# Order of the GpSimd per-iteration work (output seed, norm scale, residual seed) and the slot of the first attention normalisation on VectorE

A Trainium2 kernel in raw Bass, reviewed for correctness before it was run.

## The reference

~~~python
import numpy as np
import jax
import jax.numpy as jnp
def _softmax(x, axis=-1):
    return jax.nn.softmax(x, axis=axis)
def _gelu(x):
    return jax.nn.gelu(x, approximate=True)
def _silu(x):
    return jax.nn.silu(x)
def _sigmoid(x):
    return jax.nn.sigmoid(x)
def _layernorm(x, axis=-1, eps=1e-05):
    m = jnp.mean(x, axis=axis, keepdims=True)
    v = jnp.var(x, axis=axis, keepdims=True)
    return (x - m) / jnp.sqrt(v + eps)
def _scatter_add(tgt, idx, src, axis=0):
    return tgt.at[idx].add(src)
def _segment_sum(src, seg, n):
    return jax.ops.segment_sum(src, seg, n)
kernel_name = 'mk_macaron_d1_jaxref_r4_767e16'
def setup_inputs(seed: int=0):
    np.random.seed(seed)
    _w = jnp.asarray
    def _L0_attn_setup():
        import jax, jax.numpy as jnp
        import numpy as np
        EMBED = 256
        HEADS = 16
        key = jax.random.key(seed)
        ks = jax.random.split(key, 6)
        N, S = (1, 1024)
        half = EMBED // 2
        x = jax.random.normal(ks[0], (N, S, EMBED), dtype=jnp.float32)
        Wq = jax.random.normal(ks[1], (half, half), dtype=jnp.float32) * 0.02
        Wk = jax.random.normal(ks[2], (half, half), dtype=jnp.float32) * 0.02
        Wv = jax.random.normal(ks[3], (half, half), dtype=jnp.float32) * 0.02
        Wo = jax.random.normal(ks[4], (EMBED, half), dtype=jnp.float32) * 0.02
        bo = jnp.zeros((EMBED,), dtype=jnp.float32)
        return {'x': x, 'Wq': Wq, 'Wk': Wk, 'Wv': Wv, 'Wo': Wo, 'bo': bo}
    _L0_attn_in = _L0_attn_setup()
    def _L0_ffn_setup():
        import jax, jax.numpy as jnp
        import numpy as np
        B, N, D = (4, 512, 256)
        SPARSITY = 0.01
        key = jax.random.key(seed)
        k1, k2, k3 = jax.random.split(key, 3)
        x = jax.random.normal(k1, (B, N, D), dtype=jnp.float32)
        spatial = jax.random.normal(k2, (D, D), dtype=jnp.float32) * 0.02
        freq = jnp.fft.fft(spatial, axis=-1)
        k = int(D * SPARSITY)
        mag = jnp.abs(freq)
        kth = jax.lax.top_k(mag, k)[0][:, -1:]
        w_sparse = jnp.where(mag >= kth, freq, 0.0 + 0j)
        bias = jax.random.normal(k3, (D,), dtype=jnp.float32) * 0.01
        return {'x': x, 'w_freq_real': jnp.real(w_sparse).astype(jnp.float32), 'w_freq_imag': jnp.imag(w_sparse).astype(jnp.float32), 'bias': bias}
    _L0_ffn_in = _L0_ffn_setup()
    _d = {'L0_attn_x': _L0_attn_in['x'], 'L0_attn_Wq': _L0_attn_in['Wq'], 'L0_attn_Wk': _L0_attn_in['Wk'], 'L0_attn_Wv': _L0_attn_in['Wv'], 'L0_attn_Wo': _L0_attn_in['Wo'], 'L0_attn_bo': _L0_attn_in['bo'], 'L0_ffn_w_freq_real': _L0_ffn_in['w_freq_real'], 'L0_ffn_w_freq_imag': _L0_ffn_in['w_freq_imag'], 'L0_ffn_bias': _L0_ffn_in['bias']}
    _x0 = _d['L0_attn_x']
    _d['L0_attn_x'] = jax.random.normal(jax.random.fold_in(jax.random.key(seed), 1), (8, 512, 256), dtype=_x0.dtype)
    del _x0
    return _d
def reference(L0_attn_x, L0_attn_Wq, L0_attn_Wk, L0_attn_Wv, L0_attn_Wo, L0_attn_bo, L0_ffn_w_freq_real, L0_ffn_w_freq_imag, L0_ffn_bias):
    def _L0_attn_ref(x, Wq, Wk, Wv, Wo, bo):
        import jax, jax.numpy as jnp
        import numpy as np
        EMBED = 256
        HEADS = 16
        N, S, E = x.shape
        H = HEADS
        Dh = E // 2 // H
        scale = float(E // H) ** 0.5
        left = x[..., :E // 2]
        q = (left @ Wq.T).reshape(N, S, H, Dh)
        k = (left @ Wk.T).reshape(N, S, H, Dh)
        v = (left @ Wv.T).reshape(N, S, H, Dh)
        energy = jnp.einsum('nqhd,nkhd->nqkh', q, k)
        att = jax.nn.softmax(energy / scale, axis=2)
        out = jnp.einsum('nqkh,nkhd->nqhd', att, v)
        out = out.reshape(N, S, E // 2)
        return out @ Wo.T + bo
    def _L0_ffn_ref(x, w_freq_real, w_freq_imag, bias):
        import jax, jax.numpy as jnp
        import numpy as np
        B, N, D = (4, 512, 256)
        SPARSITY = 0.01
        w = jax.lax.complex(w_freq_real, w_freq_imag)
        x_freq = jnp.fft.fft(x, axis=-1)
        y_freq = jnp.einsum('bnd,do->bno', x_freq, w)
        y = jnp.real(jnp.fft.ifft(y_freq, axis=-1))
        return y + bias
    x = L0_attn_x
    x = x + 0.5 * _L0_ffn_ref(_layernorm(x, axis=-1), L0_ffn_w_freq_real, L0_ffn_w_freq_imag, L0_ffn_bias)
    x = x + _L0_attn_ref(_layernorm(x, axis=-1), L0_attn_Wq, L0_attn_Wk, L0_attn_Wv, L0_attn_Wo, L0_attn_bo)
    x = x + 0.5 * _L0_ffn_ref(_layernorm(x, axis=-1), L0_ffn_w_freq_real, L0_ffn_w_freq_imag, L0_ffn_bias)
    return x
_drawn_inputs = setup_inputs
def setup_inputs(seed=0):
    import zlib
    import numpy as np
    out = dict(_drawn_inputs(seed))
    spreads = {'L0_attn_bo': (0.0, 0.1)}
    factors = {'L0_attn_Wq': 8.0,
     'L0_attn_Wk': 8.0,
     'L0_attn_Wv': 8.0,
     'L0_attn_Wo': 8.0,
     'L0_ffn_bias': 6.884}
    for name, (base, spread) in spreads.items():
        noise = np.random.default_rng([zlib.crc32(name.encode()), seed]).standard_normal(out[name].shape)
        drawn = base * np.exp(spread * noise) if base else spread * noise
        out[name] = jnp.asarray(drawn.astype(out[name].dtype))
    for name, factor in factors.items():
        out[name] = (out[name] * factor).astype(out[name].dtype)
    return out
~~~

## The kernel before

This version passed the check below.

Parts that the change does not touch are left out, as marked.

~~~python
import concourse.bass as bass
from concourse import mybir
from contextlib import ExitStack
import math
F32 = mybir.dt.float32
F32R = mybir.dt.float32r
BF16 = mybir.dt.bfloat16
I32 = mybir.dt.int32
ALU = mybir.AluOpType
ACT = mybir.ActivationFunctionType
AX = mybir.AxisListType
B, S, E = 8, 512, 256
H, Dh = 16, 8
HD = H * Dh
P = 128
T = S // P
C = E // P
PARTS = 2
TERMS = PARTS * PARTS
ROWS = TERMS * Dh
LANES = P // ROWS
SLOTS = H // LANES
ROW_SIGNALS = 16 * 2 * PARTS * LANES
EPS = 1e-5
SCORE_SCALE = 1.0 / float(E // H) ** 0.5
SAFE_SCORE = 60.0
SAFE_PRODUCT = (SAFE_SCORE / SCORE_SCALE) ** 2 / 1.05
NORM_POWER = -0.5
QUADS = 16
PAIRS = 2 * QUADS
PRING = 4
SRING = 3
HALF = E // 2 + 1
COL = 32
DEN = 2 * Dh
LEFT, RIGHT = 0, 1
STEADY = {0: [("V_0", 1, RIGHT), ("F1_0a", 2, LEFT)], 1: [("F1_0", 2, LEFT), ("V_1", 1, RIGHT)],
# ... lines 38 to 43 left out
BEGIN = {0: [("LT", 1, LEFT)], 1: [("KT_0", 1, LEFT)], 2: [("KT_1", 1, LEFT)],
# ... lines 45 to 48 left out
END = {2: [("WO_0", -1, LEFT), ("WO_1", -1, RIGHT)], 3: [("WO_2", -1, LEFT), ("WO_3", -1, RIGHT)],
       9: [("F2_0a", -1, LEFT), ("F2_0", -1, LEFT)], 10: [("F2_1a", -1, LEFT)], 11: [("F2_1", -1, LEFT)],
       12: [("F2_2a", -1, LEFT), ("F2_2", -1, LEFT)], 13: [("F2_3a", -1, LEFT)], 14: [("F2_3", -1, LEFT)]}
GUARD_SLOT = 12
GUARD_STEPS = 4
PROLOGUE, EPILOGUE = -1, B
# ... lines 55 to 64 left out
ALL_JOBS = [(it, s, name, it + d, half) for it in range(PROLOGUE, EPILOGUE + 1)
            for s, jobs in sorted(slots_of(it).items()) for name, d, half in jobs]
HALF_OF = {(name, b): half for _, _, name, b, half in ALL_JOBS}
ORDER = [(it, s, name, b) for it, s, name, b, _ in ALL_JOBS if name[-1] != "a"]
INDEX = {(name, b): n for n, (_, _, name, b) in enumerate(ORDER)}
LAST_EARLY = INDEX["NT", 0]
LAST_AHEAD = INDEX["F1_3", 1]
READY = [(name, b) for _, _, name, b, _ in ALL_JOBS if not LAST_EARLY < INDEX[name.rstrip("a"), b] <= LAST_AHEAD]
def evac_count(name, b):
    return INDEX[name, b] + 1
def last_count(kind, b):
    return evac_count(kind if b == 0 else f"{kind}_1", b)
def ready_count(name, b):
    return READY.index((name, b)) + 1
# ... lines 79 to 91 left out
POWERS = [(-math.log(2.0)) ** k / math.factorial(k) for k in range(8)]
SLOT_MM = 3 * LANES
SLOT_TAKEN = 1 + LANES + 1 + 2 * LANES
SLOT_ALONE = 2 * LANES + len(POWERS) + 3
TILE_MM = SLOTS * SLOT_MM + 2
TILE_TAKEN = SLOTS * SLOT_TAKEN + 2
EXACT_MM = T * TILE_MM
EXACT_TAKEN = T * TILE_TAKEN
EXACT_ALONE = T * SLOTS * SLOT_ALONE
WHOLE = float(3 << 22) + 127.0
def build_macaron(nc, x, x_t, wq_t, wk_t, wv_t, wo_rows, bo, w_re, w_im, bias, cos_var, sin_tab, ident_in,
# ... lines 103 to 106 left out
    q_scr = nc.dram_tensor("q_scr", [PARTS, Dh, H, S], F32, kind="Internal").ap()
    k_scr = nc.dram_tensor("k_scr", [H, Dh, PARTS, S], F32, kind="Internal").ap()
    left_scr = nc.dram_tensor("left_scr", [P // 32, 32, HD // 32, T * 32], F32, kind="Internal").ap()
    x2_scr = nc.dram_tensor("x2_scr", [P // 32, 32, E // 32, T * 32], F32, kind="Internal").ap()
    ctx = ExitStack()
    with ctx:
        def sb(name, shape, dt=F32):
            return ctx.enter_context(nc.sbuf_tensor(name, shape, dt))
        def sem(name):
            return ctx.enter_context(nc.semaphore(name))
# ... lines 117 to 154 left out
        QS = [sb(f"QS{i}", [P, SLOTS, S]) for i in range(2)]
        KS = [sb(f"KS{i}", [P, SLOTS, S]) for i in range(2)]
        VS = [sb(f"VS{i}", [P, T, H, COL]) for i in range(2)]
# ... lines 158 to 179 left out
        scores = [ctx.enter_context(nc.psum_tensor(f"scores{i}", [P, 2, S], F32)) for i in range(SRING)]
        ot = ctx.enter_context(nc.psum_tensor("ot", [P, S], F32))
        misc = ctx.enter_context(nc.psum_tensor("misc", [P, S], F32))
# ... lines 183 to 277 left out
        def _(sp):
            def load_x(b):
                wait(sp, evacuated, evac_count("F1_3", b - 2) if b >= 2 else 0)
                sp.dma_start(x_in[b % 2][:, :, :].rearrange("p t e -> p (t e)"), x_v[b]).then_inc(x_loaded[b % 2], 16)
                sp.dma_start(xT_in[b % 2][:, :, :], xt_v[b]).then_inc(xt_loaded[b % 2], 16)
# ... lines 283 to 309 left out
                store_q(sp)
            def q_in(b, lanes):
                sp.wait_ge(q_stored, 16 * (b + 1))
                for lane in lanes:
                    q_rows(sp, b % 2, slice(0, SLOTS), lane, rows_loaded)
            def x2_through(b):
                sp.wait_ge(x2_turned, b + 1)
                wait(sp, xT_loaded, 16 * b)
                sp.dma_start(x2_scr.rearrange("g f k s -> (g f) (k s)"),
                             x2_blocks[:, :, :, :].rearrange("p k t s -> p (k t s)")).then_inc(x2_stored, 16)
            def xT_in_from(b):
                wait(sp, evacuated, evac_count("F2_3", b - 1) if b else 0)
                sp.wait_ge(x2_stored, 16 * (b + 1))
                sp.dma_start(xT[:, :, :, :, :].rearrange("p c g t s -> p c g (t s)"),
                             x2_scr.rearrange("g f (k c) s -> (f k) c g s", c=C)).then_inc(xT_loaded, 16)
            def left_through(b):
                sp.wait_ge(left_turned, b - 1)
                wait(sp, left_loaded, 16 * (b - 2))
                sp.dma_start(left_scr.rearrange("g f k s -> (g f) (k s)"),
                             left_blocks[:, :, :, :].rearrange("p k t s -> p (k t s)")).then_inc(left_stored, 16)
            def leftT_in(b):
                for kind in ("V", "QT"):
                    sp.wait_ge(evacuated, last_count(kind, b - 1))
                sp.wait_ge(left_stored, 16 * (b - 1))
                sp.dma_start(leftT[:, :].rearrange("p (g s) -> p g s", g=P // 32),
                             left_scr.rearrange("g f k s -> (f k) g s")).then_inc(left_loaded, 16)
            def store_out(b, i):
                sp.wait_ge(evacuated, evac_count(f"F2_{2 * i + 1}", b))
                sp.dma_start(out_v[b][:, 2 * i * E:2 * (i + 1) * E],
                             x_out[:, 2 * i:2 * i + 2, :].rearrange("p t e -> p (t e)")).then_inc(out_stored, 16)
            def store_last_out(b):
                for t in range(T):
                    sp.wait_ge(evacuated, evac_count(f"F2_{t}", b))
                    sp.dma_start(out_v[b][:, t * E:(t + 1) * E], x_out[:, t, :]).then_inc(out_stored, 16)
            sp.dma_start(wre_sb[:, :, :], w_re.rearrange("(c p) e -> p c e", p=P)).then_inc(re_loaded, 16)
            sp.dma_start(wim_sb[:, :, :], w_im.rearrange("(c p) e -> p c e", p=P)).then_inc(im_loaded, 16)
            load_x(0)
            sp.dma_start(x_in[1][:, :, :].rearrange("p t e -> p (t e)"), x_v[1]).then_inc(x_loaded[1], 16)
            sp.dma_start(ident[:, :], ident_in).then_inc(ident_loaded, 16)
            sp.dma_start(wk_sb[:, :], wk_t).then_inc(small_loaded, 16)
            sp.dma_start(wq_sb[:, :], wq_t).then_inc(small_loaded, 16)
            sp.dma_start(head_ones[:, :], head_ones_in).then_inc(small_loaded, 16)
            sp.dma_start(wv_sb[:, :], wv_t).then_inc(small_loaded, 16)
            sp.dma_start(xT_in[1][:, :, :], xt_v[1]).then_inc(xt_loaded[1], 16)
            sp.dma_start(bo_sb[:, :], bo.partition_broadcast(P)).then_inc(late_loaded, 16)
            sp.dma_start(wo_sb[:, :], wo_rows).then_inc(late_loaded, 16)
            load_x(2)
            first_rows()
            for it in range(B):
                if it == 0:
                    k_out(1)
                if it + 1 < B:
                    k_in(it + 1)
                if it >= 1:
                    x2_through(it - 1)
                    xT_in_from(it - 1)
                if it >= 1 and it + 3 < B:
                    load_x(it + 3)
                if it + 1 < B:
                    q_out(it + 1)
                if it == 0:
                    load_x(3)
                if it + 2 < B:
                    left_through(it + 2)
                if it + 1 < B:
                    q_in(it + 1, range(0, 2))
                if it + 2 < B:
                    leftT_in(it + 2)
                if it + 1 < B:
                    q_in(it + 1, range(2, LANES))
                if it >= 1:
                    store_out(it - 1, 0)
                if it + 2 < B:
                    k_out(it + 2)
                if it >= 1:
                    store_out(it - 1, 1)
            store_last_out(B - 1)
            sp.wait_ge(out_stored, 32 * (B - 1) + 16 * T)
        @block.gpsimd
        def _(pool):
            nc.gpsimd.memset(power[:, :], NORM_POWER).then_inc(consts_set, 1)
            for i in range(2):
                nc.gpsimd.memset(VS[i][:, :, :, :], 0.0).then_inc(consts_set, 1)
            nc.gpsimd.memset(v_slot[:, :, :, Dh:2 * Dh], 1.0).then_inc(v_ones, 1)
            pool.wait_ge(consts_set, 3)
            for i in range(2):
                for par in range(2):
                    nc.gpsimd.memset(VS[i][:, :, par::2, DEN + Dh * par:DEN + Dh * (par + 1)], 1.0).then_inc(consts_set, 1)
            def rstd_of(k, count, tiles=slice(0, T)):
                to = rstd[k][(count - 1) % len(rstd[k])]
                pool.wait_ge(mv_done[k], count)
                nc.gpsimd.tensor_scalar(veps[k][:, tiles], mv[k][:, tiles, 1], EPS, None, ALU.add).then_inc(veps_done[k], 1)
                pool.wait_ge(veps_done[k], count)
                nc.gpsimd.tensor_tensor(to[:, tiles], veps[k][:, tiles], power[:, tiles], ALU.pow).then_inc(rstd_done[k], 1)
            def add_row(dst, src, row, done, tiles=slice(0, T)):
                nc.gpsimd.tensor_tensor(dst[:, tiles, :], src[:, tiles, :],
                                        row[:, :].unsqueeze(1).to_broadcast([P, tiles.stop - tiles.start, E]),
                                        ALU.add).then_inc(done, 1)
            def square(parts, sq, step, b):
                pool.wait_ge(step, 2 * (b + 1))
                nc.gpsimd.tensor_tensor(sq[:, :], parts[:, 0, :], parts[:, 0, :], ALU.mult).then_inc(sq_done, 1)
            def add_rows(dst, src, row, done):
                nc.gpsimd.tensor_tensor(dst[:, 0:2, :], src[:, 0:2, :], row[:, :].unsqueeze(1).to_broadcast([P, 2, E]), ALU.add)
                add_row(dst, src, row, done, slice(2, T))
            def end_of(b):
                wait(pool, out_stored, 32 * b)
                add_rows(x_out, x2, half_bias, x2b_done)
            def begin_x2(b):
                pool.wait_ge(evacuated, evac_count("F1_3", b))
                pool.wait_ge(guarded, b + 1)
                if b >= 1:
                    pool.wait_ge(x2_turned, b)
                    pool.wait_ge(x2b_done, b)
                add_rows(x2, x1[b % 3], bo_sb, x2_begun)
            def next_x(b):
                rstd_of(0, b + 1)
                add_rows(x_in[b % 2], x_in[b % 2], half_bias, xb_done)
            pool.wait_ge(bias_set, 1)
            pool.wait_ge(x_loaded[0], 16)
            add_row(x1[0], x_in[0], half_bias, early_biased, slice(0, 2))
            rstd_of(0, 1)
            add_row(x1[0], x_in[0], half_bias, xb_done, slice(2, T))
            pool.wait_ge(x_loaded[1], 16)
            add_rows(x1[1], x_in[1], half_bias, xb_done)
            rstd_of(1, 1)
            rstd_of(0, 2)
            square(kp, sq_k, kp_step, 0)
            square(qp, sq_q, qp_step, 0)
            rstd_of(1, 2)
            pool.wait_ge(late_loaded, 32)
            begin_x2(0)
            next_x(2)
            square(kp, sq_k, kp_step, 1)
            square(qp, sq_q, qp_step, 1)
            rstd_of(1, 3)
            next_x(3)
            square(kp, sq_k, kp_step, 2)
            for it in range(1, B):
                rstd_of(2, it)
                if it + 2 < B:
                    rstd_of(1, it + 3)
                end_of(it - 1)
                if it + 1 < B:
                    square(qp, sq_q, qp_step, it + 1)
                begin_x2(it)
                if it + 3 < B:
                    next_x(it + 3)
                if it + 2 < B:
                    square(kp, sq_k, kp_step, it + 2)
            pool.wait_ge(out_stored, 32 * (B - 1))
            for i in range(2):
                pool.wait_ge(evacuated, evac_count(f"WO_{2 * i + 1}", B - 1))
                add_row(x_out, x2, half_bias, x2b_done, slice(2 * i, 2 * i + 2))
                rstd_of(2, B + i, slice(2 * i, 2 * i + 2))
        @block.scalar
        def _(act):
            act.dma_start(cos_var_sb[:, :, :], cos_var.rearrange("(c p) e -> p c e", p=P)).then_inc(re_loaded, 16)
            act.dma_start(sin_sb[:, :, :], sin_tab.rearrange("(c p) e -> p c e", p=P)).then_inc(im_loaded, 16)
            act.dma_start(bias_raw[:, :], bias.partition_broadcast(P)).then_inc(bias_loaded, 16)
            act.wait_ge(waking_set, 1)
            nc.scalar.activation(probs[0][:, 0, 0:32], waking[:, 0:32], ACT.Exp, scale=SCORE_SCALE)
            for piece, bank, copy in ((1, scores[0][:, 0], even[0]), (3, scores[1][:, 0], even[1])):
                act.wait_ge(ffn_mm, piece)
                nc.scalar.copy(copy[:, :, :], half_bank(bank)).then_inc(ffn_copied, 1)
            act.wait_ge(bias_loaded, 16)
            nc.scalar.mul(half_bias[:, :], bias_raw[:, :], 0.5).then_inc(bias_set, 1)
            for piece, bank, copy in ((5, scores[0][:, 0], even[2]), (6, scores[0][:, 1], odd)):
                act.wait_ge(ffn_mm, piece)
                nc.scalar.mul(copy[:, :, :], half_bank(bank), 0.5 / E).then_inc(ffn_copied, 1)
            act.wait_ge(misc_ready, ready_count("QT", 0))
            nc.scalar.copy(qp[:, 0, :].bitcast(F32R), bank_of("QT", 0)).then_inc(qp_step, 2)
            act.wait_ge(evacuated, evac_count("QT", 0))
            store_q(act)
            act.wait_ge(k_stored, 16)
            for lane in range(2, LANES):
                k_rows(act, 0, slice(0, 1), lane, first_rows_in)
            act.wait_ge(q_stored, 16)
            for lane in range(2, LANES):
                q_rows(act, 0, slice(0, 1), lane, first_rows_in)
            for lane in range(2, LANES):
                k_rows(act, 0, slice(1, SLOTS), lane, second_rows_in)
            for u in range(PAIRS * B):
                act.wait_ge(scores_ready, u // 2 + 1)
                wait(act, quad_done, (u - PRING) // 2 + 1)
                nc.scalar.activation(probs[u % PRING][:, :, :], scores[u % SRING][:, :, :], ACT.Exp,
                                     scale=SCORE_SCALE).then_inc(exp_done, 1)
            for i in range(2):
                act.wait_ge(lastT_ready, i + 1)
                nc.scalar.copy(xT[:, :, :, 2 * i:2 * i + 2, :].rearrange("p c g t s -> p (c g) (t s)"),
                               scores[0][:, i, :].rearrange("p (k s) -> p k s", s=2 * 32)).then_inc(lastT_copied, 1)
        @block.tensor
        def _(pe):
            mm = nc.tensor.matmul
            def spectral(bank, lhsT, rhs, step=1):
                for m in range(C):
                    cols = slice(m, None, C) if step == C else slice(m * P, (m + 1) * P)
                    for c in range(C):
                        last = mm(bank[:, m * HALF:(m + 1) * HALF], lhsT[:, c, cols], rhs[:, c, :],
                                  start=c == 0, stop=c == C - 1)
                last.then_inc(ffn_mm, 1)
            def keep_awake(n, bank=scores[1][:, 1, :]):
                for _ in range(n):
                    mm(bank, waking[:, 0:P], waking[:, :], start=True, stop=True)
            pe.wait_ge(waking_set, 1)
            keep_awake(9)
            pe.wait_ge(re_loaded, 32)
            spectral(scores[0][:, 0], wre_sb, cos_var_sb)
            pe.wait_ge(im_loaded, 32)
            spectral(scores[0][:, 1], wim_sb, sin_sb)
            spectral(scores[1][:, 0], wim_sb, cos_var_sb)
            spectral(scores[1][:, 1], wre_sb, sin_sb)
            def transpose_x2(bank, i):
                into = bank.rearrange("p (c g t s) -> p c g t s", c=C, t=2, s=32)
                for t in range(2):
                    for c in range(C):
                        last = nc.tensor.transpose(into[:, c, :, t, :], x2[:, 2 * i + t, c::C], ident[:, :])
                return last
            def by_columns(dst, terms, parts=None):
                for c in range(len(terms)) if parts is None else parts:
                    weights, rhs = terms[c]
                    for j in range(P // COL):
                        last = mm(dst[COL * j:COL * (j + 1), :], weights(j), rhs, start=c == 0, stop=c == len(terms) - 1)
                return last
            def columns_of(ap, first=0):
                return lambda j: ap[:, first + COL * j:first + COL * (j + 1)]
            def job(name, b):
                n, half = INDEX[name.rstrip("a"), b], half_of(name, b)
                bank = bank_of(name, b)
                if n <= LAST_EARLY:
                    wait(pe, evacuated, n - 3)
                elif n > LAST_AHEAD and not (b == B - 1 and name[:2] in ("WO", "F2")):
                    it, s = slot_of(name, b)
                    pe.wait_ge(evacuated, count_of_slots_to(it, s - 1))
                parts = None
                if name[0] == "F" and (name.rstrip("a") + "a", b) in HALF_OF:
                    parts = [0] if name[-1] == "a" else [1]
                kind, i = name[:2], int(name.rstrip("a")[-1]) if "_" in name else 0
                if kind == "F1":
                    pe.wait_ge(xt_loaded[b % 2], 16 * (b // 2 + 1))
                    last = by_columns(half, [(columns_of(xT_in[b % 2][:, c, :], i * P), half_ffn[:, c, :])
                                             for c in range(C)], parts)
                elif kind == "F2":
                    if b == B - 1:
                        pe.wait_ge(lastT_copied, i // 2 + 1)
                    else:
                        pe.wait_ge(xT_loaded, 16 * (b + 1))
                    last = by_columns(half, [(lambda j, c=c: xT[:, c, j, i, :], half_ffn[:, c, :]) for c in range(C)], parts)
                elif kind == "WO":
                    wait(pe, otn_ready, b + 1)
                    tokens = otn[:, :].rearrange("p (g t s) -> p g t s", g=P // 32, t=T)
# ... lines 560 to 564 left out
                elif kind in ("QT", "KT"):
                    if b < 2:
                        pe.wait_ge(evacuated, evac_count("LT", b))
                    else:
                        pe.wait_ge(left_loaded, 16 * (b - 1))
# ... lines 570 to 586 left out
                elif name == "NT":
                    pe.wait_ge(evacuated, evac_count("N", b))
                    last = mm(half[0:1, 0:P], norms[:, :], ident[:, :], start=True, stop=True)
                if LAST_EARLY < n <= LAST_AHEAD:
# ... lines 591 to 676 left out
            keep_awake(8)
            guard(0, evac_count("NT", 0))
            keep_awake(20)
            pe.wait_ge(consts_set, 7)
# ... lines 681 to 695 left out
            def last_transposes(i):
                pe.wait_ge(evacuated, evac_count(f"WO_{2 * i + 1}", B - 1))
                transpose_x2(scores[0][:, i, :], i).then_inc(lastT_ready, 1)
            for t in range(T):
                job(f"WO_{t}", B - 1)
            for i in range(2):
                last_transposes(i)
# ... lines 703 to 705 left out
        def _(dve):
# ... lines 707 to 731 left out
            def turn_x2(b, i):
                dve.wait_ge(evacuated, evac_count(f"WO_{2 * i + 1}", b))
                wait(dve, x2_stored, 16 * b)
                last = nc.vector.transpose(x2_blocks[:, :, 2 * i:2 * i + 2, :],
# ... lines 736 to 847 left out
                    heads = VS[b % 2][:, :, :, :].rearrange("p t (g j r) c -> p t g j r c", g=2, j=LANES, r=2)
                    with dve.Fori(0, T) as t:
                        with dve.Fori(0, 2) as g:
                            with dve.Fori(0, 2) as r:
                                slot = g * 2 + r
                                ready = EXACT_MM * b + t * TILE_MM + slot * SLOT_MM
                                done = EXACT_TAKEN * b + t * TILE_TAKEN + slot * SLOT_TAKEN
                                alone = EXACT_ALONE * b + t * (SLOTS * SLOT_ALONE) + slot * SLOT_ALONE
                                nc.vector.tensor_copy(q_tile[:, :].rearrange("p (g s) -> p g s", s=32).bitcast(F32R),
                                                      queries[:, bass.ds(slot, 1), :, bass.ds(t, 1), :].rearrange("p o g a s -> p (o g a) s").bitcast(F32R))
                                nc.vector.tensor_copy(k_slot[:, :].bitcast(F32R),
                                                      KS[b % 2][:, bass.ds(slot, 1), :].rearrange("p o s -> p (o s)").bitcast(F32R))
                                for kt in range(T):
                                    last = nc.vector.tensor_copy(
                                        v_slot[:, kt, :, 0:Dh],
                                        heads[:, kt, bass.ds(g, 1), :, bass.ds(r, 1), bass.ds(r * Dh, Dh)].rearrange("p a j b d -> p (a j b) d"))
                                last.then_inc(exact_taken, 1)
                                for j in range(LANES):
                                    dve.wait_ge(exact_ready, ready + 1 + j)
                                    nc.vector.tensor_reduce(top[:, :], misc[:, :], AX.X, ALU.max).then_inc(exact_step, 1)
                                    dve.wait_ge(exact_step, alone + 1 + j)
                                    nc.vector.tensor_scalar(below[:, j, :], misc[:, :], top[:, 0:1], None,
                                                            ALU.subtract).then_inc(exact_taken, 1)
                                dve.wait_ge(exact_taken, done + 1 + LANES)
                                exponentials(alone + LANES)
                                for j in range(LANES):
                                    dve.wait_ge(exact_ready, ready + 1 + LANES + 2 * j)
                                    nc.vector.tensor_copy(exactT[:, :], misc[:, :]).then_inc(exact_taken, 1)
                                    dve.wait_ge(exact_ready, ready + 2 + LANES + 2 * j)
                                    nc.vector.reciprocal(share[:, :], misc[:, Dh:2 * Dh]).then_inc(exact_step, 1)
                                    dve.wait_ge(exact_step, alone + LANES + len(POWERS) + 3 + 1 + j)
                                    nc.vector.tensor_tensor(attn[:, bass.ds(slot * Dh + COL * j, Dh)], misc[:, 0:Dh], share[:, :],
                                                            ALU.mult).then_inc(exact_taken, 1)
                        ready = EXACT_MM * b + t * TILE_MM + SLOTS * SLOT_MM
                        dve.wait_ge(exact_ready, ready + 1)
                        nc.vector.tensor_copy(attnT[:, :], misc[:, 0:P]).then_inc(exact_taken, 1)
                        dve.wait_ge(exact_ready, ready + 2)
                        row = x1[b % 3][:, bass.ds(t, 1), :].rearrange("p o e -> p (o e)")
                        nc.vector.tensor_tensor(row, misc[:, 0:E], row, ALU.add).then_inc(exact_taken, 1)
                    nc.vector.memset(QS[b % 2][:, :, :].bitcast(I32), 0)
                    for r in range(2):
                        last = nc.vector.memset(VS[b % 2][:, :, r::2, Dh * r:Dh * (r + 1)].bitcast(I32), 0)
                    last.then_inc(guarded, 1)
                with dve.Else():
                    dve.sem_inc(exact_step, EXACT_ALONE)
                    dve.sem_inc(exact_taken, EXACT_TAKEN)
                    dve.sem_inc(guarded, 1)
            def run_jobs(it, s):
                for name, b in evacuated_at(it, s):
                    evacuate(name, b)
                for name, b in evacuated_at(it, s):
                    kind, i = name[:2], int(name[-1]) if "_" in name else 0
                    if kind == "F1":
                        for t in ([i - 1] if i else []) + ([i] if i == T - 1 else []):
                            dve.wait_ge(evacuated, evac_count(f"F1_{t}", b))
                            norm_stats(1, x1[b % 3], t, t == T - 1)
                        if i == T - 1:
                            norm_moments(1, b + 1)
                    elif kind == "WO" and i % 2:
                        turn_x2(b, i // 2)
            def last_jobs():
                b = B - 1
                for i in range(2):
                    tiles = range(2 * i, 2 * i + 2)
                    for t in tiles:
                        evacuate(f"WO_{t}", b)
                    dve.wait_ge(evacuated, evac_count(f"WO_{2 * i + 1}", b))
                    for t in tiles:
                        norm_stats(2, x2, t, t == tiles[-1])
                    norm_moments(2, b + 1 + i, tiles)
                for t in range(T):
                    evacuate(f"F2_{t}", b)
            def fold(dst, cosines, sines, low, high, pieces, copies):
                dve.wait_ge(ffn_mm, pieces)
                dve.wait_ge(ffn_copied, copies)
                nc.vector.tensor_tensor(dst[:, :, 0:HALF], cosines[:, :, :], sines, low).then_inc(ffn_summed, 1)
                nc.vector.tensor_tensor(dst[:, :, HALF:E], cosines[:, :, HALF - 2:0:-1], sines[:, :, HALF - 2:0:-1],
                                        high).then_inc(ffn_summed, 1)
            nc.vector.memset(waking[:, :].bitcast(I32), 0).then_inc(waking_set, 1)
            fold(are_t, even[0], half_bank(scores[0][:, 1]), ALU.add, ALU.subtract, 2, 1)
            norm0_stats(0, range(0, 2))
            dve.wait_ge(ffn_mm, 3)
            nc.vector.memset(cos_var_sb[0:1, 0, :], 1.0).then_inc(row0_set, 1)
            fold(aim_t, even[1], half_bank(scores[1][:, 1]), ALU.subtract, ALU.add, 4, 2)
            norm0_stats(0, range(2, T))
            norm_moments(0, 1)
            fold(half_ffn, even[2], odd[:, :, :], ALU.subtract, ALU.add, 6, 4)
            for s in range(T):
                run_jobs(PROLOGUE, s)
            norm0_stats(1)
            left_half(0)
            norm_moments(0, 2)
            for s in range(T, T + 6):
                run_jobs(PROLOGUE, s)
            guard(0)
            for s in range(T + 6, 2 * T + 6):
                run_jobs(PROLOGUE, s)
            left_half(1)
            for it in range(B):
                for s in range(QUADS):
                    run_jobs(it, s)
                    if s == 7:
                        take_values(it, 0)
                    if s == 15:
                        take_values(it, 1)
                    if s == 14:
                        normalize(it, 0)
                    if s == 0 and it >= 1:
                        normalize(it - 1, 1)
                    if it >= 1:
                        if s == 4:
                            for t in range(2):
                                norm_stats(2, x2, t, False)
                        if s == 5:
                            for t in range(2, T):
                                norm_stats(2, x2, t, t == T - 1)
                            norm_moments(2, it)
                    else:
                        if s == 0:
                            norm0_stats(2, range(0, 2))
                        if s == 1:
                            norm0_stats(2, range(2, T))
                            norm_moments(0, 3)
                    if it + 2 < B:
                        if s == 8:
                            left_half(it + 2, range(0, 2 if it else T))
                        if s == 9 and it:
                            left_half(it + 2, range(2, T))
                        if s == (9 if it else 8):
                            turn_left(it + 2)
                    if it + 3 < B:
                        if s == 11:
                            norm0_stats(it + 3, range(0, 2))
                        if s == 13:
                            norm0_stats(it + 3, range(2, T))
                            norm_moments(0, it + 4)
                    if s == GUARD_SLOT and it + 1 < B:
                        guard(it + 1)
            normalize(B - 1, 1)
            last_jobs()
def kernel(L0_attn_x, L0_attn_Wq, L0_attn_Wk, L0_attn_Wv, L0_attn_Wo, L0_attn_bo,
           L0_ffn_w_freq_real, L0_ffn_w_freq_imag, L0_ffn_bias):
    import numpy as np
    import concourse.bacc as bacc
    from concourse.bass_utils import run_bass_kernel_spmd
    wo_rows = np.zeros((P, E), np.float32)
    wo = np.asarray(L0_attn_Wo)
    for h in range(H):
        g, j, par = h // 8, (h % 8) // 2, h % 2
        r = COL * j + DEN * g + Dh * par
        wo_rows[r:r + Dh, :] = wo[:, h * Dh:(h + 1) * Dh].T
    angle = 2.0 * np.pi * (np.outer(np.arange(E), np.arange(HALF)) % E) / E
    heads = np.empty(H, np.int64)
    for h in range(H):
        lane, slot = place(h)
        heads[SLOTS * lane + slot] = h
    by_head = (heads[:, None] * Dh + np.arange(Dh)[None, :]).ravel()
    by_dim = (heads[None, :] * Dh + np.arange(Dh)[:, None]).ravel()
    head_ones = np.zeros((P, 2, 32), np.float32)
    head_ones[np.arange(P), 0, np.arange(P) // Dh] = 1.0
    head_ones[np.arange(P), 1, np.arange(P) % H] = 1.0
    x_t = np.asarray(L0_attn_x).reshape(B, P, T, E).transpose(0, 3, 2, 1).reshape(B, E, S)
    cos_var = np.cos(angle).astype(np.float32)
    cos_var[0] = 0.0
    import ml_dtypes
    arrays = {
        "x": np.ascontiguousarray(L0_attn_x),
        "x_t": np.ascontiguousarray(x_t),
        "wq_t": np.ascontiguousarray(np.asarray(L0_attn_Wq)[by_dim].T),
        "wk_t": np.ascontiguousarray(np.asarray(L0_attn_Wk)[by_head].T),
        "wv_t": np.ascontiguousarray(np.asarray(L0_attn_Wv).T),
        "wo_rows": wo_rows,
        "bo": np.ascontiguousarray(L0_attn_bo),
        "w_re": np.ascontiguousarray(L0_ffn_w_freq_real),
        "w_im": np.ascontiguousarray(L0_ffn_w_freq_imag),
        "bias": np.ascontiguousarray(L0_ffn_bias),
        "cos_var": cos_var,
        "sin_tab": np.sin(angle).astype(np.float32),
        "ident_in": np.eye(P, dtype=np.float32),
        "head_ones_in": head_ones.astype(ml_dtypes.bfloat16),
    }
    nc = bacc.Bacc("TRN2", target_bir_lowering=False, num_devices=1)
    args = [nc.dram_tensor(n, a.shape, mybir.dt.from_np(a.dtype), kind="ExternalInput").ap()
            for n, a in arrays.items()]
    out = nc.dram_tensor("out", (B, S, E), F32, kind="ExternalOutput").ap()
    build_macaron(nc, *args, out)
    r = run_bass_kernel_spmd(nc, [arrays], core_ids=[0])
    return r.results[0]["out"]
~~~

## The change

The change shortens the chain between one sequence's output projection and the next residual. GpSimd now seeds `x_out` from `x2` as soon as the `WO` evacuations are done, computes the third norm's scale, and then starts the next `x2` at once. The scale for the attention norm and the squares follow after that. VectorE normalises the first half of the attention output two slots earlier, in slot 12, which takes work away from the end of the iteration.

~~~diff
--- before.py
+++ after.py
@@ -411,8 +411,9 @@
             def add_rows(dst, src, row, done):
                 nc.gpsimd.tensor_tensor(dst[:, 0:2, :], src[:, 0:2, :], row[:, :].unsqueeze(1).to_broadcast([P, 2, E]), ALU.add)
                 add_row(dst, src, row, done, slice(2, T))
             def end_of(b):
+                pool.wait_ge(evacuated, evac_count(f"WO_{T - 1}", b))
                 wait(pool, out_stored, 32 * b)
                 add_rows(x_out, x2, half_bias, x2b_done)
             def begin_x2(b):
                 pool.wait_ge(evacuated, evac_count("F1_3", b))
@@ -444,15 +445,15 @@
             rstd_of(1, 3)
             next_x(3)
             square(kp, sq_k, kp_step, 2)
             for it in range(1, B):
+                end_of(it - 1)
                 rstd_of(2, it)
+                begin_x2(it)
                 if it + 2 < B:
                     rstd_of(1, it + 3)
-                end_of(it - 1)
                 if it + 1 < B:
                     square(qp, sq_q, qp_step, it + 1)
-                begin_x2(it)
                 if it + 3 < B:
                     next_x(it + 3)
                 if it + 2 < B:
                     square(kp, sq_k, kp_step, it + 2)
@@ -949,9 +950,9 @@
                     if s == 7:
                         take_values(it, 0)
                     if s == 15:
                         take_values(it, 1)
-                    if s == 14:
+                    if s == 12:
                         normalize(it, 0)
                     if s == 0 and it >= 1:
                         normalize(it - 1, 1)
                     if it >= 1:
~~~

## The check

The check is the build for the chip, then a run in the instruction-level simulator with its race detector on. The run must end, and the outputs must be finite and agree with the reference within bounds. The ways it can end:

A. it passes
B. a data race: two accesses to the same memory (SBUF, PSUM or DRAM) that nothing orders, a PSUM bank conflict among them
C. a semaphore race: a wait that different increments can meet, or an increment or clear that is not ordered with a wait and can change what the wait sees
D. deadlock or hang: instructions wait on each other for ever, whether the build finds the cycle, the simulator stops, or the run times out
E. NaN or inf turns up in an output or on the way
F. wrong values: finite, but they differ from the reference by more than the check allows
G. a read of memory that was never written or still holds another tile's data, or an access out of bounds
H. the build refuses the kernel: no space, an operand or instruction that the hardware rules do not allow, or a check of the builder such as low-precision accumulation
I. the chip stops the program with an error

## The review, before the run

**GpSimd, `end_of(it-1)` now first.** It reads `x2` and writes `x_out`. Until now `rstd_of(2, it)` stood in front of it, and its `mv_done[2]` wait implied that every `WO` evacuation had finished. The move drops that cover. The new line `pool.wait_ge(evacuated, evac_count(f"WO_{T - 1}", b))` replaces it with b = it-1. `turn_x2` and the tail of the GpSimd program use the same kind of count before reading `x2`, so it does mean that `x2` is complete. `norm_stats` and `turn_x2` may run beside it, but they only read.

**`x_out` reuse.** `wait(pool, out_stored, 32 * b)` with b = it-1 covers both stores of sequences 0..it-2. A store of sequence it-1 cannot fill the count early. It needs the `F2` evacuations, which need the seeded `x_out` that this very call produces. Earlier `F2` writes are ordered through the stores.

**`begin_x2(it)` moved ahead of `rstd_of(1, it+3)` and the q square.** It overwrites `x2`, which has these earlier users:
- `norm_stats(2, x2, …)`, covered because `rstd_of(2, it)` still precedes it and waits `mv_done[2] >= it`.
- `turn_x2`, covered by `x2_turned >= it`.
- GpSimd's own read in `end_of`, covered by `x2b_done >= it`. That is exactly the count after the calls for 0..it-1.

Its input `x1[it % 3]` is covered by `F1_3` and by `guarded >= it+1`. Neither tensor needs the waits it no longer inherits, `mv_done[1] >= it+3` and `qp_step` among them. `F2` works on the seeded `x_out`. The old placement could already overwrite `x2` early in the `F2` phase.

**Deadlock, traced at trip `it`.**
- The `WO` evacuations of it-1 need `otn`, plus `x2_begun` from the previous GpSimd trip. VectorE's own norm statistics at slots 4 and 5 put them by about slot 5.
- `out_stored >= 32*(it-1)` comes from SP's previous trip, whose inputs are also previous-trip work.
- `guarded >= it+1` comes from `guard(it)` at slot 12 of trip it-1.
- `F1_3` of `it` dates from trip it-2.
- `x2_turned` needs `x2_stored >= 16*(it-1)`, again from SP's previous trip.

So GpSimd reaches `rstd_of(1, it+3)` without needing VectorE past roughly slot 5. `left_half(it+2)` at slot 8 may wait longer, but no cycle forms. `rstd_of(2, it)` is needed only by `F2` later in the trip.

**Counts.** Each call still runs once per trip. The shared `sq_done` keeps its q/k order, because only other work moved around the two `square` calls. `veps`, `mv` and `rstd` of each k keep their order. Their calls inherit the same waits as before or more.

**VectorE, `normalize(it, 0)` at slot 12.** Its input comes from `take_values(it, 0)` at slot 7, still earlier on the same engine. `take_values(it, 1)` stays at slot 15, so a shared buffer is not overwritten early. `otn` is read by the `WO` matmuls of it-1. VectorE has waited for and evacuated those by slot 5, so a later VectorE write of `otn` is ordered after them.

Within slot 12 it now runs before `guard(it + 1)` instead of after. The guard's visible exact branch touches the tensors of it+1, the bank `misc` and its own scratch.

The body of `normalize` is not shown. `normalize(B - 1, 1)` follows `take_values(B-1, 1)` directly, so its own waits must already order it without help from intervening work.

**Boundaries.** `WO_3` exists in `INDEX` for b = 0..B-2, and the last trip uses END slots 2 and 3. The tail for B-1 is unchanged. Shapes, dtypes, memory and arithmetic are unchanged, so H, G and numerics have little room.

**Least trusted place.** The hidden body of `normalize`, in case a scratch tensor or step count depends on its place relative to the guard or the slot 13 statistics. Next is `begin_x2` losing its inherited waits.

Chances: A 0.88, B 0.04, C 0.01, D 0.03, E 0.005, F 0.02, G 0.005, H 0.005, I 0.005.

Forecast: A

## The result

The version passed the check. It also gave the right result on a Trainium2 chip.

## An earlier try

An earlier version of this change failed with a data race:

~~~text
RaceCondition: Single-core race (core 0)
WRITE(x2) without proper synchronization with prior op READ(x2) which is DVE instruction #145, but this WRITE is only synchronized with DVE instructions through #142.
Prior Instruction I-6039 : DVE BNStats out=[dt.float32@stats2_set:[[24, 128], [1, 6]]] in=[dt.float32@x2_set:[[1024, 128], [1, 256]]] 
Current Instruction I-472 :  PL TensorTensor wait:S[x2b_done]>=1 out=[dt.float32@x2_set:[[1024, 128], [1, 512]]] in=[dt.float32@x1_1_set:[[1024, 128], [1, 512]], dt.float32@bo_sb_set:[[256, 128], [0, 2], [1, 256]]] op=AluOpType.add 
~~~

From that version to this one:

~~~diff
--- before.py
+++ after.py
@@ -441,20 +441,20 @@
             begin_x2(0)
             next_x(2)
             square(kp, sq_k, kp_step, 1)
             square(qp, sq_q, qp_step, 1)
             rstd_of(1, 3)
             next_x(3)
             square(kp, sq_k, kp_step, 2)
             for it in range(1, B):
                 end_of(it - 1)
+                rstd_of(2, it)
                 begin_x2(it)
-                rstd_of(2, it)
                 if it + 2 < B:
                     rstd_of(1, it + 3)
                 if it + 1 < B:
                     square(qp, sq_q, qp_step, it + 1)
                 if it + 3 < B:
                     next_x(it + 3)
                 if it + 2 < B:
                     square(kp, sq_k, kp_step, it + 2)
             pool.wait_ge(out_stored, 32 * (B - 1))
~~~

## Which parts matter

Each of these was run through the same check:

- the change without its part at lines 415 to 415 (from `wait(pool, out_stored, 32 * b)`) of the kernel before: failed with a data race ("RaceCondition: Single-core race (core 0) / WRITE(x2) without proper synchronization with prior op READ(x2) which is Pool instruction #43, but this WRITE is only synchronized with Pool instructions through #41. / Prior Instruction I-465 :  PL TensorTensor out=[dt.float32@x_out_set:[[1024, 128], [1, 512]]] in=[dt.float32@x2_set:[[1024, 128], [1, 512]], dt.float32@half_bias_set:[[256, 128], [0, 2], [1, 256]]] op=AluOpType.add ")
- the change without its part at lines 448 to 454 (from `rstd_of(2, it)`) of the kernel before: passed the check
- the change without its part at lines 953 to 953 (from `if s == 14:`) of the kernel before: passed the check

## Why

The riskiest part is GpSimd's use of `x2`. It is read by `end_of`, by VectorE's statistics and by VectorE's turning, and then overwritten by `begin_x2`. Two slips in this area were run, and both ended in a data race.

**`end_of` reading `x2`.** In the kernel before, `rstd_of(2, it)` stood in front of `end_of(it - 1)`. Its `mv_done[2]` wait held GpSimd until VectorE had finished its statistics on `x2`, which come after the `WO` evacuations. The new order puts `end_of(it - 1)` first, so that cover is gone.

`wait(pool, out_stored, 32 * b)` does not replace it. It counts stores of earlier sequences, two of 16 each, and for b = 0 it asks for nothing. The added line `pool.wait_ge(evacuated, evac_count(f"WO_{T - 1}", b))` supplies the order.

The run without that line failed. A WRITE of `x2` met a prior Pool read, I-465, the first half of the `x_out` seed, and was ordered with Pool only through #41 while the read was #43. The tool text does not print the writer. It cannot well be the next `begin_x2`, which waits on `x2b_done`. The `WO` evacuation is the likely one, so the read had come too early.

The need for the line comes from the reorder. The kernel before has neither and passed. The run with the line but with the old order also passed.

**`begin_x2` overwriting `x2`.** Its own waits cover the turning (`pool.wait_ge(x2_turned, b)`) and GpSimd's own read (`pool.wait_ge(x2b_done, b)`). `add_rows` increments once per call, so after `end_of(0)` to `end_of(b - 1)` the count is exactly b. None of its waits covers the reads in `norm_stats(2, x2, …)`. Those run at slots 4 and 5, after the `WO` jobs that turn `x2`.

They are covered because `rstd_of(2, it)` precedes the call and waits `pool.wait_ge(mv_done[k], count)` with count `it`. `norm_moments(2, it)` follows the last statistics on VectorE.

The earlier try decides this. It had `begin_x2(it)` before `rstd_of(2, it)` and failed. I-472, waiting `x2b_done>=1`, was ordered with VectorE only through #142, while a BNStats read of `x2` was #145. `x2b_done>=1` is `begin_x2` with b = 1, so this is the first trip of the loop. Swapping the two calls back gave the version that passed.

**No deadlock.** On VectorE in trip `it`, the `WO` evacuations of `it - 1` come before the statistics at slots 4 and 5 (the printed `END` table puts the jobs at slots 2 and 3; the steady table is left out), and the moments come at slot 5. GpSimd's `end_of(it - 1)` waits for the former and `rstd_of(2, it)` for the latter. `begin_x2(it)` then needs `guarded >= it + 1`, which `guard(it)` gives at slot 12 of trip `it - 1`. `end_of` also waits for SP's stores of earlier sequences. As far as the printed lines show, none of the waits up to `begin_x2(it)` needs this trip's later GpSimd output. The run ended.

**`normalize(it, 0)` at slot 12.** It stays after `take_values(it, 0)` at slot 7 on the same engine, and now precedes `guard(it + 1)` in the same slot. The run with slot 14 restored passed too, so either slot is accepted.

**Not settled.** The bodies of `normalize` and `evacuate` are left out above, so their own waits rest on the passing run. Nothing shown says whether the run took the guard's exact branch, and no run shows how much time the change saves.

## On a chip

The version also gave the right result on a Trainium2 chip, but one run shows one set of timings. The Trainium skill's GPSIMD Engine Reference says that consecutive Pool instructions do not order the Q7 cores against each other. By the code, `end_of` and `begin_x2` work partition by partition and have the `x2b_done` wait between them, so that hazard should not arise here.

## The review in hindsight

The forecast was right, and two steps decided it. The first said of the moved `end_of`: "The move drops that cover. The new line … replaces it". The run without that line failed with a race on `x2`, which confirms it.

The second listed the earlier users of `x2` before `begin_x2` and said the statistics are "covered because `rstd_of(2, it)` still precedes it and waits `mv_done[2] >= it`". The earlier try, with those two calls in the other order, raced on exactly that BNStats read.

The ranking of trust was slightly off. It put the body of `normalize` first, while the runs show that both slots pass. The order of `end_of`, `rstd_of(2, it)` and `begin_x2` is where the small slips broke the kernel, and "`begin_x2` losing its inherited waits" came only second.

## What to carry to other kernels

When calls on one engine are reordered, list for each moved call the waits it used to inherit from the calls in front of it, and check every reader and writer of its buffers against the waits that remain. A call whose name concerns another tensor, such as a norm's scale, may be the only thing that orders a later overwrite with another engine's reads. Where a move drops such a cover, put an explicit wait into the moved call, on the producer's count before a read and on the readers' counts before an overwrite, or keep the covering call in front.
